# A change to a kernel

A Trainium2 kernel in raw Bass. Each change is traced through the code before it is run; then its result is given, and at the end why.

## The inputs

From the reference program:

~~~python
kernel_name = 'mk_decoder_preln_d1_seqx_r4_0ad0e3'
~~~

The reference program's inputs, by name, type and shape:

~~~text
x: float32 [8, 512, 256]
ctx_512: float32 [8, 512, 128]
L0_attn_W_qkv: float32 [768, 256]
L0_attn_b_qkv: float32 [768]
L0_attn_W_out: float32 [256, 256]
L0_attn_b_out: float32 [256]
L0_xattn_Wk: float32 [256, 256]
L0_xattn_bk: float32 [256]
L0_xattn_Wq: float32 [256, 256]
L0_xattn_bq: float32 [256]
L0_xattn_Wv: float32 [256, 256]
L0_xattn_bv: float32 [256]
L0_xattn_Wck: float32 [128, 256]
L0_xattn_bck: float32 [256]
L0_xattn_Wcq: float32 [256, 256]
L0_xattn_bcq: float32 [256]
L0_xattn_Wcv: float32 [128, 256]
L0_xattn_bcv: float32 [256]
L0_xattn_Wp: float32 [256, 256]
L0_xattn_bp: float32 [256]
L0_ffn_Wg: float32 [256, 16]
L0_ffn_w1: float32 [16, 256, 1024]
L0_ffn_w2: float32 [16, 1024, 256]
~~~

## The kernel

This version passes the check below. Parts that the changes do not touch are left out, as marked.

~~~python
from contextlib import ExitStack
import numpy as np
import concourse.bass as bass
from concourse import mybir
F32 = mybir.dt.float32
F16 = mybir.dt.float16
BF16 = mybir.dt.bfloat16
U32 = mybir.dt.uint32
ALU = mybir.AluOpType
ACT = mybir.ActivationFunctionType
AX_X = mybir.AxisListType.X
P = 128
NB, T, D, DC = 8, 512, 256, 128
H, HD = 16, 16
TT = T // P
FT = D // P
GH = 4
NG = H // GH
SLOTS = NG * TT * 2
S_UNITS = H * TT
RING_S = RING_K = 3
LEAD = 12
E, CAP, F = 16, NB * T // 16, 1024
FF = F // P
PART = 64
STACK = 3 * HD
MROWS = STACK + 2
PAIRS = H // 2
S_BANKS = ((1, 2), (0, 1), (2, 0)) * 10 + ((1, 2), (1, 0))
WSCALE = 16.0
MSCALE = 1024.0
SM_SCALE = HD ** -0.5
P_RING = 4
PACKED = 16 * 2 * FT
NO_ROW = 65536
NEG = -1e30
LN_EPS = 1e-5
def q_from(kind, kt):
    return kt * P if kind == "B" else 0
class Body:
    def __init__(self, kind, prev, nxt, nx2, n, dn=0, route=False):
        self.kind, self.prev, self.nxt, self.nx2, self.route = kind, prev, nxt, nx2, route
        self.parity = n % 2
        self.fin = prev if prev in ("A", "C") else None
        self.attn_slot = 16 if kind else 7
        self.ln_slot, self.norm_slot = (5, 9) if nx2 == "B" else (2, 6)
        self.load_slots = (6, 7, 8, 9, 11, 12, 15, 16) if kind else (2, 2, 3, 3, 4, 4, 5, 5)
        self.n, self.dn = n, dn
        self.base, self.stride, self.i = {}, {}, 0
    def at(self, sem, k=0):
        return self.base[sem] + self.i * self.stride.get(sem, 0) + k if self.stride.get(sem, 0) \
            else self.base[sem] + k
    def batch(self, ahead=0):
        n = self.n + ahead
        if n < NB:
            return n + self.dn * self.i if self.dn else n
        b = (n - NB) // 2
        return b + (self.dn // 2) * self.i if self.dn else b
# ... lines 59 to 100 left out
    def av(self, t):
        kind = self.kind if t >= 3 else self.prev
        if not kind:
            return None
        half = (t + 1) % 2
        unit = (t - 3 - half) % SLOTS
        first = q_from(kind, unit % 8 // 2)
        q0, q1 = max(first, half * T // 2), (half + 1) * T // 2
        return (t < 3, unit, q0, q1, q0 == first) if q0 < q1 else None
    def av_count(self, t):
        return sum(self.av(i) is not None for i in range(t + 1))
    def jobs(self):
        out = []
        if self.nxt:
            out += [(2, "v", 0), (4, "v", 1), (29, "negmax", 0)]
        if self.kind:
            out += [(5, "negmax", 1), (13, "negmax", 2), (21, "negmax", 3)]
        if self.nx2 == "A":
            out += [(6, "xT", 0), (7 if self.n < 0 else 8, "xT", 1)]
            out += [({-2: 9, -1: 17}[self.n] + 2 * j if self.n < 0 else 10 + 4 * j, "proj", j) for j in range(4)]
        if self.nx2 == "B":
            out += [(9, "xT", 0), (11, "xT", 1), (14, "proj", 0), (16, "proj", 1), (18, "proj", 2), (22, "proj", 3)]
        if self.nx2 == "C":
            out += [(7, "ctxT", 0), (9, "proj", 0), (11, "proj", 1), (14, "proj", 2), (17, "proj", 3)]
        if self.fin:
            out += [(23 + (self.nx2 == "B"), "out", 0), (27, "out", 1)] if self.kind else [(8, "out", 0), (9, "out", 1)]
        if self.route:
            out += [(19, "zT", 0), (20, "zT", 1), (22, "logits", 0), (25, "count", 0)]
        return sorted(out, key=lambda j: j[0])
    def freed(self, idx):
        if idx < 0:
            return ("rope_in" if self.n < 0 else "negmax_rows" if self.kind else "route_dve"), 0
        _, name, j = self.jobs()[idx]
        if name == "proj":
            return ("rope_in" if self.nx2 == "A" else "lo_out"), j + 1
        if name == "negmax":
            return "negmax_rows", (j if j else 4) if self.kind else 1
        return {"xT": ("xT_lo", j + 1), "ctxT": ("ctxT_lo", 1), "zT": ("zT_out", j + 1), "v": ("v_out", 2 * j + 2),
                "out": ("x_out", j + 1), "logits": ("route_dve", 2),
                "count": ("route_dve", 12)}[name]
ROUTE_STEPS = 18
LOADS = [(qk, hh, rows, kept) for qk, halves in ((0, ((0, 0, 1), (1, 0, 2))), (1, ((0, 0, 2), (2, 1, 1))))
# ... lines 143 to 170 left out
def stretches(eng, blocks):
    for times, bodies in blocks:
        if times == 1:
            for b in bodies:
                yield b
        else:
            with eng.Fori(0, times) as i:
                for b in bodies:
                    b.i = i
                    yield b
                    b.i = 0
def need(eng, sem, value):
    if not isinstance(value, int) or value > 0:
        eng.wait_ge(sem, value)
def build(nc, a):
    blocks, total = plan()
    ctx = ExitStack()
    with ctx:
        def sb(name, shape, dt):
            return ctx.enter_context(nc.sbuf_tensor(name, shape, dt))
        def sem(name):
            return ctx.enter_context(nc.semaphore(name))
        parts_dram = nc.dram_tensor("parts_scratch", [2, 2, 2, 2, HD, PAIRS * T], F16).ap()
        recip_dram = nc.dram_tensor("recip_scratch", [H, T], F32).ap()
        rows_dram = nc.dram_tensor("rows_scratch", [E * CAP, D], F32).ap()
        back_dram = nc.dram_tensor("back_scratch", [E * CAP, D + 2], F32).ap()
        psS = ctx.enter_context(nc.psum_tensor("psS", [P, RING_S, T], F32))
        psK = ctx.enter_context(nc.psum_tensor("psK", [P, RING_K, T], F32))
        psO = ctx.enter_context(nc.psum_tensor("psO", [P, T], F32))
        psM = ctx.enter_context(nc.psum_tensor("psM", [P, T], F32))
        X = sb("X", [P, NB, TT * D], F32)
# ... lines 202 to 204 left out
        V = sb("V", [P, 2, TT, H * 2 * HD], F32)
        parts = sb("parts", [P, 2, FT, 2, T], F16)
        xn = sb("xn", [P, TT, D], F32)
        xT = sb("xT", [P, 2, FT, T], F16)
        U = sb("U", [P, 2, T], F32)
# ... lines 210 to 227 left out
        ctxT = shared[:, 1536:2048].bitcast(F16).rearrange("p (a t) -> p a t", a=2)
        zT = shared[:, 2048:3072].rearrange("p (f t) -> p f t", f=FT)
        back = shared[:, 3072:3072 + TT * (D + 2)].rearrange("p (t d) -> p t d", t=TT)
# ... lines 231 to 252 left out
        scatter_to = sb("scatter_to", [P, TT], U32)
# ... lines 254 to 264 left out
        zeros = spare[:, 0:2048]
# ... lines 266 to 283 left out
        x0_in, x1_in, x_in, w_in, wqkv_in, bias_in, cst_in, w_hi, w_lo = (
            sem(n) for n in ("x0_in", "x1_in", "x_in", "w_in", "wqkv_in", "bias_in", "cst_in", "w_hi", "w_lo"))
        rows_zero, spare_set, stack_set, cst_set, v_ones, misc_set = (
            sem(n) for n in ("rows_zero", "spare_set", "stack_set", "cst_set", "v_ones", "misc_set"))
# ... lines 288 to 293 left out
        def s_unit(b, t, j):
            u = 2 * (t + LEAD) + j
            later = u >= S_UNITS
            return later, u % S_UNITS, 2 * t + j if b.kind else 2 * t + j - 2 * (SLOTS - LEAD)
        def pair_of(u):
            return u // 8, u % 8 // 2
        def has_s(b, later):
            return b.nxt if later else b.kind
        products = ((0, 0), (0, 1), (1, 0))
        def product(out, left, right, ks):
            steps = [(k, x, y) for k in ks for x, y in products]
            for k, x, y in steps:
                mm = nc.tensor.matmul(out, left(x, k), right(y, k), start=(k, x, y) == steps[0], stop=(k, x, y) == steps[-1])
            return mm
        def stack_of(parity, q_or_k):
            return stack[:, parity, q_or_k, :].rearrange("p (h t) -> p h t", h=PAIRS)
        def v_of(parity):
            return V[:, parity, :, :].rearrange("p k (h c) -> p k h c", h=H)
        def evacuated(b, t):
            if t == 2 and b.prev:
                return NG - 1
            return t // 8 - 1 if b.kind and t > 2 and t % 8 == 2 else None
        def expert_hi(act, e, c, loaded, which):
            src, dst, came, used, out = ((w1_sb[c], w1_parts[c], ew1_in[c], (hid_done, e * 4 - 4), w1_hi),
                                         (w2_sb[c], w2_parts[c], ew2_in[c], (y_done, e - 1), w2_hi))[which]
            act.wait_ge(came, loaded)
            need(act, *used)
            for k in range(2):
                n = src.shape[1] // 2
                o = nc.scalar.mul(dst[:, 0, n * k:n * (k + 1), :], src[:, n * k:n * (k + 1), :], WSCALE)
            o.then_inc(out, 1)
        block = ctx.enter_context(nc.Block())
        @block.sync
        def _(sp):
# ... lines 328 to 336 left out
            def load_rest():
                for n in range(2, NB):
                    sp.dma_start(X[:, n, :].rearrange("p (t d) -> p t d", t=TT),
                                 a["x"][n].rearrange("(t p) d -> p t d", p=P)).then_inc(x_in, 16)
            def load_weights():
                sp.dma_start(raw_o, a["W_out_T"].rearrange("(k p) n -> p k n", p=P)).then_inc(w_in, 16)
                for j, name in enumerate(("L0_xattn_Wq", "L0_xattn_Wk", "L0_xattn_Wv", "L0_xattn_Wcq")):
                    sp.dma_start(raw_x[:, j, :, :], a[name].rearrange("(k p) n -> p k n", p=P)).then_inc(w_in, 16)
                sp.dma_start(raw_c[:, 0, :], a["L0_xattn_Wck"]).then_inc(w_in, 16)
                sp.dma_start(raw_c[:, 1, :], a["L0_xattn_Wcv"]).then_inc(w_in, 16)
                sp.dma_start(raw_p, a["L0_xattn_Wp"].rearrange("(k p) n -> p k n", p=P)).then_inc(w_in, 16)
                sp.dma_start(wg[:, :, :], a["L0_ffn_Wg"].rearrange("(k p) n -> p k n", p=P)).then_inc(w_in, 16)
            rows_flat, back_flat = (d.rearrange("(p r) d -> p (r d)", p=P) for d in (rows_dram, back_dram))
            def clear(k):
                dst = rows_flat if k < 4 else back_flat
                n = 2048 if k < 8 else 64
                sp.dma_start(dst[:, 2048 * (k % 4 if k < 8 else 4):][:, 0:n], zeros[:, 0:n]).then_inc(rows_zero, 16)
            for b in stretches(sp, blocks):
                np_ = 1 - b.parity
                jobs = b.jobs()
                for t in range(SLOTS):
# ... lines 358 to 365 left out
                        for par in range(2):
                            for hh in range(2):
                                sp.dma_start(stack[PART * hh + STACK:PART * hh + MROWS, par, 1, :], mconst).then_inc(stack_set, 16)
                    if 1 <= b.n <= 5 and t in (19, 27) and 2 * b.n + t // 27 < 11:
                        sp.wait_ge(s["av_done"], b.at("av_done", b.av_count(t)))
                        clear(2 * b.n + t // 27 - 2)
                    if b.route and t == 14:
                        need(sp, s["x_out"], b.at("x_out", 2 if b.fin else 0))
                        gb = b.batch(-1) if b.kind is None else b.batch(-2)
                        sp.dma_start(a["out"][bass.ds(gb, 1)].rearrange("o (t p) d -> p (o t) d", p=P),
                                     X[:, bass.ds(gb, 1), :].rearrange("p o (t d) -> p (o t) d", t=TT)).then_inc(s["x_stored"], 16)
                    if t == 0 and b.nx2 == "C":
                        need(sp, s["ctxT_out"], b.at("ctxT_out"))
# ... lines 379 to 382 left out
                    for slot, name, g in jobs:
                        if name == "negmax" and t == slot:
                            sp.wait_ge(s["negmax_rows"], b.at("negmax_rows", g if b.kind and g else (4 if b.kind else 1)))
                            for part in range(2):
                                sp.dma_start(stack_of(b.parity if g else np_, 0)[STACK + part::PART, 2 * g:2 * g + 2, :],
                                             mrows[:, part, :]).then_inc(s[f"negmax_in_{g % 2}"], 16)
                    g = evacuated(b, t if t == 2 else t - 4)
                    if g is not None and t != 6:
# ... lines 391 to 408 left out
                    if b.nxt and t in b.load_slots:
                        sp.wait_ge(s["parts_stored"], b.at("parts_stored"))
                        if b.kind:
                            sp.wait_ge(s["av_done"], b.at("av_done", b.av_count(t)))
                        for i in [i for i, slot in enumerate(b.load_slots) if slot == t]:
                            qk, hh, at, (kept, n) = LOADS[i]
# ... lines 415 to 430 left out
                                sp.dma_start(parts_dram[b.parity, qk, ft, 1 - half if qk else half].rearrange("d (h t) -> h d t", h=PAIRS),
                                             parts[:, qk, ft, half, :]).then_inc(s["parts_stored"], 16)
                    if b.n == 23 and t == 16:
                        sp.wait_ge(rows_zero, 16 * 9)
                        for c in range(2):
                            sp.dma_start(w1_sb[c], a["L0_ffn_w1"][c].rearrange("(k p) f -> p k f", p=P)).then_inc(ew1_in[c], 16)
                            sp.dma_start(w2_sb[c], a["L0_ffn_w2"][c].rearrange("(k p) m -> p k m", p=P)).then_inc(ew2_in[c], 16)
            sp.wait_ge(s["scattered"], total["scattered"])
            def load_rows(e, c):
                sp.dma_start(rows_sb[c], rows_dram[bass.ds(e * CAP, CAP), :].rearrange("(s p) m -> p s m", p=P)
                             ).then_inc(rows_in[c], 16)
# ... lines 442 to 457 left out
        def _(pe):
            pe.wait_ge(cst_in, 16)
            pe.wait_ge(wqkv_in, 16 * 8)
            for b in stretches(pe, blocks):
# ... lines 462 to 468 left out
                for t in range(SLOTS):
# ... lines 470 to 485 left out
                    def maxima():
                        later, u, k = s_unit(b, t, 0)
                        kind = has_s(b, later)
                        if not kind:
                            return
                        par = np_ if later else b.parity
                        hp, qt = pair_of(u)
                        if later and u == 0:
                            if b.n in (-1, 0):
                                pe.wait_ge(stack_set, 16 * 4)
                            pe.wait_ge(s["stack_in"], b.at("stack_in", 16 * len(LOADS)))
                        need(pe, s["max_done"], b.at("max_done", k - 1))
                        n = (qt + 1) * P if kind == "B" else T
                        banks = S_BANKS[u // 2]
                        for hh in range(2):
                            rows = slice(PART * hh, PART * hh + STACK)
                            mm = nc.tensor.matmul(psS[:, banks[hh], 0:n], stack_of(par, 0)[rows, hp, qt * P:(qt + 1) * P],
                                                  stack_of(par, 1)[rows, hp, 0:n], start=True, stop=kind != "B",
                                                  skip_group_check=kind == "B")
                            if kind != "B":
                                mm.then_inc(s["scores_q"], 1)
                        if kind == "B":
                            for hh in range(2):
                                rows = slice(PART * hh, PART * (hh + 1))
                                nc.tensor.matmul(psS[:, banks[hh], n - P:n], unit_a[rows, :], mask_q[rows, :], start=False,
                                                 stop=False, skip_group_check=True)
                            for hh in range(2):
                                rows = slice(PART * hh, PART * (hh + 1))
                                mm = nc.tensor.matmul(psS[:, banks[hh], n - PART:n], unit_b[rows, :], mask_q[rows, 0:PART],
                                                      start=False, stop=True, skip_group_check=True)
                                mm.then_inc(s["scores_q"], 1)
                    def exponents():
                        if not b.kind:
                            return
                        g, kt, w = t // 8, t % 8 // 2, 2 * t
                        if t % 8 == 0:
                            pe.wait_ge(s[f"negmax_in_{g % 2}"], b.at(f"negmax_in_{g % 2}", (0, 32, 32, 64)[g]))
                        need(pe, s["exp_done"], b.at("exp_done", w - 1))
                        q0 = q_from(b.kind, kt)
                        hp = 2 * g + t % 2
                        banks = S_BANKS[t]
                        for hh in range(2):
                            rows = slice(PART * hh, PART * hh + MROWS)
                            mm = nc.tensor.matmul(psK[:, banks[hh], q0:T], stack_of(b.parity, 1)[rows, hp, kt * P:(kt + 1) * P],
                                                  stack_of(b.parity, 0)[rows, hp, q0:T],
                                                  start=True, stop=b.kind != "B", skip_group_check=b.kind == "B")
                            if b.kind != "B":
                                mm.then_inc(s["scores_k"], 1)
                        if b.kind == "B":
                            for hh in range(2):
                                rows = slice(PART * hh, PART * (hh + 1))
                                nc.tensor.matmul(psK[:, banks[hh], q0:q0 + PART], unit_a[rows, :], mask_k[rows, PART:P], start=False,
                                                 stop=False, skip_group_check=True)
                            for hh in range(2):
                                rows = slice(PART * hh, PART * (hh + 1))
                                mm = nc.tensor.matmul(psK[:, banks[hh], q0:q0 + P], unit_b[rows, :], mask_k[rows, :], start=False,
                                                      stop=True, skip_group_check=True)
                                mm.then_inc(s["scores_k"], 1)
                    maxima()
                    exponents()
                    for idx, (slot, name, j) in enumerate(jobs):
                        if slot != t:
                            continue
                        freed = b.freed(idx - 1)
                        need(pe, s[freed[0]], b.at(*freed))
                        if name == "xT" or name == "zT":
                            route = name == "zT"
                            ln_no = int(b.nx2 in ("A", "B")) + 1 if route else 1
# ... lines 554 to 559 left out
                                mm = nc.tensor.transpose(psM[:, tt * P:(tt + 1) * P], ctx_sb[:, tt, :], ident)
                        elif name == "proj":
                            ft, qk = j // 2, j % 2
                            if j == 0 and b.nx2 != "C":
                                pe.wait_ge(s["xT_lo"], b.at("xT_lo", 2))
                                if b.n < 0:
                                    pe.wait_ge(w_lo, 1)
# ... lines 567 to 570 left out
                            else:
                                def w(x, k):
                                    if b.nx2 == "A":
                                        return wqkv[:, x, k, qk * D + ft * P:qk * D + (ft + 1) * P]
                                    return wx[:, 3 if b.nx2 == "C" else qk, x, k, ft * P:(ft + 1) * P]
                                mm = product(psM[:, :], w, lambda y, k: xT[:, y, k, :], range(FT))
                        elif name == "v":
                            for i in range(2):
                                tt = 2 * j + i
                                out = psM[:, i * D:(i + 1) * D]
                                if b.nxt == "C":
# ... lines 582 to 587 left out
                        elif name == "negmax":
                            k = j if b.kind and j else (4 if b.kind else 1)
                            g = j if b.kind else 0
                            pe.wait_ge(s["max_done"], b.at("max_done", 2 * (8 * ((j or 4) - 1) + 4) if b.kind else 16))
                            mm = nc.tensor.transpose(psM[0:TT * GH, 0:P], negmax[:, g % 2, :], ident)
                        elif name == "out":
                            pe.wait_ge(s["attn_out"], b.at("attn_out", 1))
                            w = wo1 if b.fin == "A" else wp
                            for i in range(2):
                                tt = 2 * j + i
                                mm = product(psM[:, i * D:(i + 1) * D], lambda x, k: attn[:, x, k, tt * P:(tt + 1) * P],
                                             lambda y, k: w[:, y, k, :], range(FT))
                        elif name == "logits":
                            pe.wait_ge(s["zT_out"], b.at("zT_out", 2))
                            pe.wait_ge(w_in, 16 * 9)
                            for tt in range(TT):
                                for k in range(FT):
                                    mm = nc.tensor.matmul(psM[:, tt * E:(tt + 1) * E], zT[:, k, tt * P:(tt + 1) * P],
                                                          wg[:, k, :], start=k == 0, stop=k == FT - 1)
# ... lines 607 to 610 left out
                                    w = tri if o == tt else ones_bf[:, :]
                                    mm = nc.tensor.matmul(psM[:, tt * E:(tt + 1) * E], w, onehot[:, o * E:(o + 1) * E],
                                                          start=o == 0, stop=o == min(tt, TT - 1))
                        mm.then_inc(s["jobs_done"], 1)
            pe.wait_ge(s["route_dve"], total["route_dve"])
            pe.wait_ge(s["av_out"], total["av_out"])
            def transpose_rows(c, loaded, free):
                pe.wait_ge(rows_in[c], loaded)
                need(pe, rows_lo, free)
                for m in range(FT):
                    for st in range(2):
                        mm = nc.tensor.transpose(psR[c][:, m * CAP + st * P:m * CAP + (st + 1) * P],
                                                 rows_sb[c][:, st, m * P:(m + 1) * P], ident)
                mm.then_inc(rowsT_done, 1)
            def hidden(e, c):
                pe.wait_ge(w1_lo, e + 1)
                pe.wait_ge(rows_lo, e + 1)
                for f2 in range(FF // 2):
                    need(pe, hid_lo, e * 4 + f2 - 3)
                    for i in range(2):
                        f = 2 * f2 + i
                        mm = product(psH[f2][:, i * CAP:(i + 1) * CAP], lambda x, k: w1_parts[c][:, x, k, f * P:(f + 1) * P],
                                     lambda y, k: rowsT[c][:, y, k, :], range(FT))
                    mm.then_inc(hid_done, 1)
            def output(e, c, free):
                pe.wait_ge(w2_lo, e + 1)
                pe.wait_ge(hid_lo, e * 4 + 4)
                need(pe, y_out, free)
                for st in range(2):
                    mm = product(psY[c][:, st * D:(st + 1) * D], lambda x, f: hT[c][:, x, f, st * P:(st + 1) * P],
                                 lambda y, f: w2_parts[c][:, y, f, :], range(FF))
                mm.then_inc(y_done, 1)
# ... lines 643 to 748 left out
            def rows_high(e, c):
                act.wait_ge(rowsT_done, e + 1)
                need(act, hid_done, e * 4 - 4)
                nc.scalar.copy(rowsT[c][:, 0, :, :], psR[c].rearrange("p (m s) -> p m s", m=FT)).then_inc(rows_hi, 1)
            def relu_high(e, c, f2):
                act.wait_ge(hid_done, e * 4 + f2 + 1)
                if f2 == 0:
                    need(act, y_done, e - 1)
                nc.scalar.activation(hT[c][:, 0, 2 * f2:2 * f2 + 2, :], psH[f2].rearrange("p (f s) -> p f s", f=2), ACT.Relu
                                     ).then_inc(hid_hi, 1)
            def step(e, c, loaded, ahead=True):
                relu_high(e, c, 0)
                if ahead:
                    expert_hi(act, e + 1, 1 - c, loaded, 0)
                for f2 in range(1, 4):
                    relu_high(e, c, f2)
                if ahead:
                    rows_high(e + 1, 1 - c)
                    expert_hi(act, e + 1, 1 - c, loaded, 1)
# ... lines 768 to 778 left out
        def _(dve):
# ... lines 780 to 782 left out
            def expert_lo(e, c, which):
                src, dst, hi, out = ((w1_sb[c], w1_parts[c], w1_hi, w1_lo), (w2_sb[c], w2_parts[c], w2_hi, w2_lo))[which]
                dve.wait_ge(hi, e + 1)
                nc.vector.scalar_tensor_tensor(out=dst[:, 1, :, :], in0=src, scalar=WSCALE, in1=dst[:, 0, :, :],
                                               op0=ALU.mult, op1=ALU.subtract).then_inc(out, 1)
            def split_low(high, low, k):
                dve.wait_ge(w_hi, k)
                nc.vector.scalar_tensor_tensor(out=low[0], in0=low[1], scalar=WSCALE, in1=high[0],
                                               op0=ALU.mult, op1=ALU.subtract).then_inc(w_lo, 1)
# ... lines 792 to 820 left out
            for b in stretches(dve, blocks):
# ... lines 822 to 824 left out
                for t in range(SLOTS):
# ... lines 826 to 889 left out
                    for idx, (slot, name, j) in enumerate(jobs):
# ... lines 891 to 922 left out
                        elif name == "out":
                            dve.wait_ge(s["jobs_done"], done)
                            need(dve, s["x_bias"], b.at("x_bias", 0))
                            xs = X[:, bass.ds(b.batch(-1), 1), 2 * j * D:2 * (j + 1) * D].rearrange("p o d -> p (o d)")
                            nc.vector.scalar_tensor_tensor(out=xs, in0=psM[:, :], scalar=1.0 / WSCALE, in1=xs,
                                                           op0=ALU.mult, op1=ALU.add).then_inc(s["x_out"], 1)
                    if b.route:
                        layernorm(b, b.batch(-1) if b.kind is None else b.batch(-2), t, 12, ln + 1)
                        def chain(ins, k):
                            ins.then_inc(s["route_dve"], 1)
                            dve.wait_ge(s["route_dve"], b.at("route_dve", k))
                        def wide(j):
                            return rt[:, j, :].rearrange("p (t e) -> p t e", e=E)
                        def over(j):
                            return rs[:, j, :, None].to_broadcast([P, TT, E])
                        gb = b.batch(-1) if b.kind is None else b.batch(-2)
                        idx = [i for i, job in enumerate(jobs) if job[1] == "logits"][0]
                        if t == 22:
                            dve.wait_ge(s["jobs_done"], b.at("jobs_done", idx + 1))
                            logits = psM[:, 0:TT * E].rearrange("p (t e) -> p t e", e=E)
                            chain(nc.vector.tensor_reduce(rs[:, 0, :], logits, AX_X, ALU.max), 1)
                            chain(nc.vector.tensor_tensor(wide(0), logits, over(0), ALU.subtract), 2)
                        if t == 23:
                            dve.wait_ge(s["route_exp"], b.at("route_exp", 1))
                            chain(nc.vector.tensor_reduce(rs[:, 1, :], wide(1), AX_X, ALU.add), 3)
                            chain(nc.vector.reciprocal(rs[:, 2, :], rs[:, 1, :]), 4)
# ... lines 949 to 953 left out
                            chain(nc.vector.tensor_reduce(rs[:, 4, :], wide(4), AX_X, ALU.min), 9)
                            chain(nc.vector.tensor_tensor(wide(5), wide(4), over(4), ALU.is_equal), 10)
                            nc.vector.tensor_copy(onehot[:, :], rt[:, 5, :]).then_inc(s["onehot_out"], 1)
                        if t == 25:
                            dve.wait_ge(s["jobs_done"], b.at("jobs_done", idx + 2))
                            before = psM[:, 0:TT * E].rearrange("p (t e) -> p t e", e=E)
                            chain(nc.vector.tensor_tensor(wide(0), before, filled[:, None, :].to_broadcast([P, TT, E]), ALU.add), 11)
                            chain(nc.vector.tensor_tensor(filled[:, :], psM[:, TT * E:(TT + 1) * E], filled[:, :], ALU.add), 12)
# ... lines 962 to 974 left out
            def rows_low(e, c):
                dve.wait_ge(rows_hi, e + 1)
                nc.vector.tensor_tensor(rowsT[c][:, 1, :, :], psR[c].rearrange("p (m s) -> p m s", m=FT), rowsT[c][:, 0, :, :],
                                        ALU.subtract).then_inc(rows_lo, 1)
            def relu_low(e, c, split=False):
                for f2 in range(FF // 2):
                    if split and f2 == 1:
                        expert_lo(e + 1, 1 - c, 0)
                    dve.wait_ge(hid_hi, e * 4 + f2 + 1)
                    nc.vector.scalar_tensor_tensor(out=hT[c][:, 1, 2 * f2:2 * f2 + 2, :], in0=psH[f2].rearrange("p (f s) -> p f s", f=2),
                                                   scalar=0.0, in1=hT[c][:, 0, 2 * f2:2 * f2 + 2, :],
                                                   op0=ALU.max, op1=ALU.subtract).then_inc(hid_lo, 1)
            def result(e, c, loaded, put):
                dve.wait_ge(back_in[c], loaded)
                dve.wait_ge(y_done, e + 1)
                need(dve, put_done[c], put)
                nc.vector.tensor_scalar(put_to[:, c, :], back_sb[c][:, :, D + 1], -1.0, float(NO_ROW), ALU.mult, ALU.add)
                for st in range(2):
                    o = nc.vector.scalar_tensor_tensor(out=eo_sb[c][:, st, :], in0=psY[c][:, st * D:(st + 1) * D],
                                                       scalar=back_sb[c][:, st, D:D + 1], in1=back_sb[c][:, st, 0:D],
                                                       op0=ALU.mult, op1=ALU.add)
                o.then_inc(y_out, 1)
            def step(e, c, loaded, put):
                relu_low(e, c, split=True)
                rows_low(e + 1, 1 - c)
                result(e - 1, 1 - c, loaded, put)
                expert_lo(e + 1, 1 - c, 1)
# ... lines 1002 to 1013 left out
        def _(pool):
# ... lines 1015 to 1019 left out
            def rstd_of(b, k):
                need(pool, s["ln_var"], b.at("ln_var", k))
                nc.gpsimd.tensor_tensor(rstd[:, :], lnt[:, 6, :], minus_half[:, :], ALU.pow).then_inc(s["ln_rstd"], 1)
            for b in stretches(pool, blocks):
                jobs = b.jobs()
                ln = int(b.nx2 in ("A", "B"))
                for t in range(SLOTS):
# ... lines 1027 to 1039 left out
                        nc.gpsimd.tensor_tensor(attn_b if b.prev == "B" else recipB[:, :, :], packed[:, :, :],
                                                recipB[:, :, :], ALU.mult).then_inc(s["attn_mul"], 1)
# ... lines 1042 to 1049 left out
                    for slot, name, j in jobs:
                        if name == "proj" and b.nx2 == "A":
                            if t == slot + 1:
                                pool.wait_ge(s["rope_in"], b.at("rope_in", j + 1))
                                if j > 1 or b.n < 0:
                                    need(pool, s["rope_out"], b.at("rope_out", j - 1))
                                nc.gpsimd.tensor_tensor(rope_c[:, j % 2, :], rope_x[:, j % 2, :], rope_cs[:, 0, :], ALU.mult
                                                        ).then_inc(s["rope_cos"], 1)
                                pool.wait_ge(s["rope_cos"], b.at("rope_cos", j + 1))
                                pool.wait_ge(s[f"swap_in_{j % 2}"], b.at(f"swap_in_{j % 2}", 32 * (j // 2 + 1)))
                                nc.gpsimd.tensor_tensor(rope_s[:, j % 2, :], rope_s[:, j % 2, :], rope_cs[:, 1, :], ALU.mult
                                                        ).then_inc(s["rope_sin"], 1)
                                pool.wait_ge(s["rope_sin"], b.at("rope_sin", j + 1))
                                nc.gpsimd.tensor_tensor(rope_s[:, j % 2, :], rope_s[:, j % 2, :], rope_c[:, j % 2, :], ALU.add
                                                        ).then_inc(s["rope_out"], 1)
                            if t == slot + (5 if b.n < 0 else 7):
                                pool.wait_ge(s["hi_out"], b.at("hi_out", j + 1))
                                nc.gpsimd.tensor_tensor(parts[:, j % 2, j // 2, 1, :], rope_s[:, j % 2, :], parts[:, j % 2, j // 2, 0, :],
                                                        ALU.subtract).then_inc(s["lo_out"], 1)
# ... lines 1069 to 1073 left out
                        gb = b.batch(-1) if b.kind is None else b.batch(-2)
                        nc.gpsimd.tensor_copy(back[:, :, 0:D], X[:, bass.ds(gb, 1), :].rearrange("p o (t d) -> p (o t) d", t=TT)
                                              ).then_inc(s["back_set"], 1)
                    if b.route and t == 28:
                        pool.wait_ge(s["index_out"], b.at("index_out", 1))
                        nc.gpsimd.tensor_tensor(back[:, :, D], rs[:, 3, :], gate_scale[:, :], ALU.mult).then_inc(s["gate_set"], 1)
                        pool.wait_ge(rows_zero, 16 * 9)
                        pool.wait_ge(s["gate_set"], b.at("gate_set", 1))
                        for tt in range(TT):
                            nc.gpsimd.indirect_dma_start(
                                out=rows_dram[:, :], out_offset=bass.IndirectOffsetOnAxis(ap=scatter_to[:, tt:tt + 1], axis=0),
                                in_=xn[:, tt, :], in_offset=None, bounds_check=E * CAP - 1, oob_is_err=False
                            ).then_inc(s["scattered"], 16)
                        for tt in range(TT):
                            nc.gpsimd.indirect_dma_start(
                                out=back_dram[:, :], out_offset=bass.IndirectOffsetOnAxis(ap=scatter_to[:, tt:tt + 1], axis=0),
                                in_=back[:, tt, :], in_offset=None, bounds_check=E * CAP - 1, oob_is_err=False
                            ).then_inc(s["back_scattered"], 16)
            out_rows_dram = a["out"].rearrange("n t d -> (n t) d")
            def load_back(e):
                nc.gpsimd.dma_start(back_sb[e % 2], back_dram[e * CAP:(e + 1) * CAP, :].rearrange("(s p) m -> p s m", p=P)
                                    ).then_inc(back_in[e % 2], 16)
            pool.wait_ge(s["back_scattered"], total["back_scattered"])
            pool.wait_ge(s["av_out"], total["av_out"])
            for e in range(2):
                load_back(e)
            pool.wait_ge(s["x_stored"], total["x_stored"])
            for e in range(E):
                c = e % 2
                pool.wait_ge(y_out, e + 1)
                if e + 2 < E:
                    load_back(e + 2)
# ... lines 1106 to 1110 left out
def _constants():
# ... lines 1112 to 1115 left out
    before = (i[:, None] < i[None, :]).astype(np.float32)
    number = np.tile(np.arange(E, dtype=np.float32), (P, TT))
# ... lines 1118 to 1125 left out
def kernel(**inputs):
# ... lines 1127 to 1141 left out
    for name, v in arrays.items():
        feed[f"in_{name}_dram"] = v
        aps[name] = nc.dram_tensor(f"in_{name}_dram", v.shape, _mybir.dt.from_np(v.dtype), kind="ExternalInput").ap()
    aps["out"] = nc.dram_tensor("out_0_dram", (NB, T, D), _mybir.dt.from_np(_np.dtype("float32")), kind="ExternalOutput").ap()
# ... lines 1146 to 1149 left out
~~~

## The check

Each version is built for the chip and then run in the instruction-level simulator with its race detector on. The run must end, and the outputs must be finite and agree with the reference within bounds. A version can fail by a data race, a semaphore race, a deadlock, NaN or inf, wrong values, a read of memory that it has not written, or a refusal by the build. The simulator fills memory that was never written with NaN and refuses most reads of bytes that still belong to an earlier tile.

## Change 1, to the kernel above

~~~diff
--- before.py
+++ after.py
@@ -31,6 +31,7 @@
 MSCALE = 1024.0
 SM_SCALE = HD ** -0.5
 P_RING = 4
+FILL_SLOTS = (18, 20, 22, 24, 26, 28)
 PACKED = 16 * 2 * FT
 NO_ROW = 65536
 NEG = -1e30
@@ -43,7 +44,9 @@
         self.parity = n % 2
         self.fin = prev if prev in ("A", "C") else None
         self.attn_slot = 16 if kind else 7
-        self.ln_slot, self.norm_slot = (5, 9) if nx2 == "B" else (2, 6)
+        self.ln_slot, self.norm_slot = 2, (9 if nx2 == "B" else 6)
+        self.logits_slot, self.count_slot = (20, 23) if kind else (22, 25)
+        self.scatter_slots = (25, 26, 27, 28, 29, 30, 31, 31) if kind else (28,) * 8
         self.load_slots = (6, 7, 8, 9, 11, 12, 15, 16) if kind else (2, 2, 3, 3, 4, 4, 5, 5)
         self.n, self.dn = n, dn
         self.base, self.stride, self.i = {}, {}, 0
@@ -115,18 +118,25 @@
             out += [(2, "v", 0), (4, "v", 1), (29, "negmax", 0)]
         if self.kind:
             out += [(5, "negmax", 1), (13, "negmax", 2), (21, "negmax", 3)]
+        if self.nx2 in ("A", "B"):
+            out += [(6, "xT", 0), (7 if self.n < 0 else 8, "xT", 1)]
         if self.nx2 == "A":
-            out += [(6, "xT", 0), (7 if self.n < 0 else 8, "xT", 1)]
-            out += [({-2: 9, -1: 17}[self.n] + 2 * j if self.n < 0 else 10 + 4 * j, "proj", j) for j in range(4)]
+            out += [({-2: 9, -1: 17}[self.n] + 2 * j if self.n < 0 else 11 + 4 * j, "proj", j) for j in range(4)]
         if self.nx2 == "B":
-            out += [(9, "xT", 0), (11, "xT", 1), (14, "proj", 0), (16, "proj", 1), (18, "proj", 2), (22, "proj", 3)]
+            out += [((11, 15, 18, 23)[j], "proj", j) for j in range(4)]
         if self.nx2 == "C":
-            out += [(7, "ctxT", 0), (9, "proj", 0), (11, "proj", 1), (14, "proj", 2), (17, "proj", 3)]
+            out += [(6, "ctxT", 0), (9, "proj", 0), (11, "proj", 1), (15, "proj", 2), (25 if self.route else 17, "proj", 3)]
         if self.fin:
-            out += [(23 + (self.nx2 == "B"), "out", 0), (27, "out", 1)] if self.kind else [(8, "out", 0), (9, "out", 1)]
+            first = 24 if self.nx2 in ("C", None) else 25 if self.nx2 == "A" else 26
+            out += [(first, "out", 0), (28 if self.nx2 in ("A", "B") else 27, "out", 1)] if self.kind else [(8, "out", 0), (9, "out", 1)]
         if self.route:
-            out += [(19, "zT", 0), (20, "zT", 1), (22, "logits", 0), (25, "count", 0)]
+            first = 17 if self.kind else 19
+            out += [(first, "zT", 0), (first + 1, "zT", 1), (self.logits_slot, "logits", 0), (self.count_slot, "count", 0)]
         return sorted(out, key=lambda j: j[0])
+    def parted(self, name, j):
+        if not self.kind or name not in ("v", "out", "proj", "logits"):
+            return False
+        return name != "proj" or not (self.nx2 == "C" and j % 2 == 1)
     def freed(self, idx):
         if idx < 0:
             return ("rope_in" if self.n < 0 else "negmax_rows" if self.kind else "route_dve"), 0
@@ -300,9 +310,9 @@
         def has_s(b, later):
             return b.nxt if later else b.kind
         products = ((0, 0), (0, 1), (1, 0))
-        def product(out, left, right, ks):
+        def product(out, left, right, ks, part=slice(None)):
             steps = [(k, x, y) for k in ks for x, y in products]
-            for k, x, y in steps:
+            for k, x, y in steps[part]:
                 mm = nc.tensor.matmul(out, left(x, k), right(y, k), start=(k, x, y) == steps[0], stop=(k, x, y) == steps[-1])
             return mm
         def stack_of(parity, q_or_k):
@@ -348,9 +358,9 @@
                 sp.dma_start(wg[:, :, :], a["L0_ffn_Wg"].rearrange("(k p) n -> p k n", p=P)).then_inc(w_in, 16)
             rows_flat, back_flat = (d.rearrange("(p r) d -> p (r d)", p=P) for d in (rows_dram, back_dram))
             def clear(k):
-                dst = rows_flat if k < 4 else back_flat
-                n = 2048 if k < 8 else 64
-                sp.dma_start(dst[:, 2048 * (k % 4 if k < 8 else 4):][:, 0:n], zeros[:, 0:n]).then_inc(rows_zero, 16)
+                dst = rows_flat if k < 16 else back_flat
+                n = 512 if k < 32 else 64
+                sp.dma_start(dst[:, 512 * (k % 16 if k < 32 else 16):][:, 0:n], zeros[:, 0:n]).then_inc(rows_zero, 16)
             for b in stretches(sp, blocks):
                 np_ = 1 - b.parity
                 jobs = b.jobs()
@@ -366,9 +376,9 @@
                         for par in range(2):
                             for hh in range(2):
                                 sp.dma_start(stack[PART * hh + STACK:PART * hh + MROWS, par, 1, :], mconst).then_inc(stack_set, 16)
-                    if 1 <= b.n <= 5 and t in (19, 27) and 2 * b.n + t // 27 < 11:
+                    if 0 <= b.n <= 5 and t in FILL_SLOTS and 6 * b.n + FILL_SLOTS.index(t) < 33:
                         sp.wait_ge(s["av_done"], b.at("av_done", b.av_count(t)))
-                        clear(2 * b.n + t // 27 - 2)
+                        clear(6 * b.n + FILL_SLOTS.index(t))
                     if b.route and t == 14:
                         need(sp, s["x_out"], b.at("x_out", 2 if b.fin else 0))
                         gb = b.batch(-1) if b.kind is None else b.batch(-2)
@@ -431,7 +441,7 @@
                                 sp.dma_start(parts_dram[b.parity, qk, ft, 1 - half if qk else half].rearrange("d (h t) -> h d t", h=PAIRS),
                                              parts[:, qk, ft, half, :]).then_inc(s["parts_stored"], 16)
                     if b.n == 23 and t == 16:
-                        sp.wait_ge(rows_zero, 16 * 9)
+                        sp.wait_ge(rows_zero, 16 * 33)
                         for c in range(2):
                             sp.dma_start(w1_sb[c], a["L0_ffn_w1"][c].rearrange("(k p) f -> p k f", p=P)).then_inc(ew1_in[c], 16)
                             sp.dma_start(w2_sb[c], a["L0_ffn_w2"][c].rearrange("(k p) m -> p k m", p=P)).then_inc(ew2_in[c], 16)
@@ -544,10 +554,13 @@
                     maxima()
                     exponents()
                     for idx, (slot, name, j) in enumerate(jobs):
-                        if slot != t:
+                        parted = b.parted(name, j)
+                        if t not in (slot - int(parted), slot):
                             continue
-                        freed = b.freed(idx - 1)
-                        need(pe, s[freed[0]], b.at(*freed))
+                        begins, ends = t == slot - int(parted), t == slot
+                        if begins:
+                            freed = b.freed(idx - 1)
+                            need(pe, s[freed[0]], b.at(*freed))
                         if name == "xT" or name == "zT":
                             route = name == "zT"
                             ln_no = int(b.nx2 in ("A", "B")) + 1 if route else 1
@@ -560,7 +573,7 @@
                                 mm = nc.tensor.transpose(psM[:, tt * P:(tt + 1) * P], ctx_sb[:, tt, :], ident)
                         elif name == "proj":
                             ft, qk = j // 2, j % 2
-                            if j == 0 and b.nx2 != "C":
+                            if j == 0 and b.nx2 != "C" and begins:
                                 pe.wait_ge(s["xT_lo"], b.at("xT_lo", 2))
                                 if b.n < 0:
                                     pe.wait_ge(w_lo, 1)
@@ -573,9 +586,10 @@
                                     if b.nx2 == "A":
                                         return wqkv[:, x, k, qk * D + ft * P:qk * D + (ft + 1) * P]
                                     return wx[:, 3 if b.nx2 == "C" else qk, x, k, ft * P:(ft + 1) * P]
-                                mm = product(psM[:, :], w, lambda y, k: xT[:, y, k, :], range(FT))
+                                mm = product(psM[:, :], w, lambda y, k: xT[:, y, k, :], range(FT),
+                                             slice(0 if begins else 3, 6 if ends else 3))
                         elif name == "v":
-                            for i in range(2):
+                            for i in range(0 if begins else 1, 2 if ends else 1):
                                 tt = 2 * j + i
                                 out = psM[:, i * D:(i + 1) * D]
                                 if b.nxt == "C":
@@ -591,16 +605,18 @@
                             pe.wait_ge(s["max_done"], b.at("max_done", 2 * (8 * ((j or 4) - 1) + 4) if b.kind else 16))
                             mm = nc.tensor.transpose(psM[0:TT * GH, 0:P], negmax[:, g % 2, :], ident)
                         elif name == "out":
-                            pe.wait_ge(s["attn_out"], b.at("attn_out", 1))
+                            if begins:
+                                pe.wait_ge(s["attn_out"], b.at("attn_out", 1))
                             w = wo1 if b.fin == "A" else wp
-                            for i in range(2):
+                            for i in range(0 if begins else 1, 2 if ends else 1):
                                 tt = 2 * j + i
                                 mm = product(psM[:, i * D:(i + 1) * D], lambda x, k: attn[:, x, k, tt * P:(tt + 1) * P],
                                              lambda y, k: w[:, y, k, :], range(FT))
                         elif name == "logits":
-                            pe.wait_ge(s["zT_out"], b.at("zT_out", 2))
-                            pe.wait_ge(w_in, 16 * 9)
-                            for tt in range(TT):
+                            if begins:
+                                pe.wait_ge(s["zT_out"], b.at("zT_out", 2))
+                                pe.wait_ge(w_in, 16 * 9)
+                            for tt in range(0 if begins else 2, TT if ends else 2):
                                 for k in range(FT):
                                     mm = nc.tensor.matmul(psM[:, tt * E:(tt + 1) * E], zT[:, k, tt * P:(tt + 1) * P],
                                                           wg[:, k, :], start=k == 0, stop=k == FT - 1)
@@ -611,7 +627,8 @@
                                     w = tri if o == tt else ones_bf[:, :]
                                     mm = nc.tensor.matmul(psM[:, tt * E:(tt + 1) * E], w, onehot[:, o * E:(o + 1) * E],
                                                           start=o == 0, stop=o == min(tt, TT - 1))
-                        mm.then_inc(s["jobs_done"], 1)
+                        if ends:
+                            mm.then_inc(s["jobs_done"], 1)
             pe.wait_ge(s["route_dve"], total["route_dve"])
             pe.wait_ge(s["av_out"], total["av_out"])
             def transpose_rows(c, loaded, free):
@@ -937,12 +954,12 @@
                             return rs[:, j, :, None].to_broadcast([P, TT, E])
                         gb = b.batch(-1) if b.kind is None else b.batch(-2)
                         idx = [i for i, job in enumerate(jobs) if job[1] == "logits"][0]
-                        if t == 22:
+                        if t == b.logits_slot:
                             dve.wait_ge(s["jobs_done"], b.at("jobs_done", idx + 1))
                             logits = psM[:, 0:TT * E].rearrange("p (t e) -> p t e", e=E)
                             chain(nc.vector.tensor_reduce(rs[:, 0, :], logits, AX_X, ALU.max), 1)
                             chain(nc.vector.tensor_tensor(wide(0), logits, over(0), ALU.subtract), 2)
-                        if t == 23:
+                        if t == b.logits_slot + 1:
                             dve.wait_ge(s["route_exp"], b.at("route_exp", 1))
                             chain(nc.vector.tensor_reduce(rs[:, 1, :], wide(1), AX_X, ALU.add), 3)
                             chain(nc.vector.reciprocal(rs[:, 2, :], rs[:, 1, :]), 4)
@@ -954,8 +971,9 @@
                             chain(nc.vector.tensor_reduce(rs[:, 4, :], wide(4), AX_X, ALU.min), 9)
                             chain(nc.vector.tensor_tensor(wide(5), wide(4), over(4), ALU.is_equal), 10)
                             nc.vector.tensor_copy(onehot[:, :], rt[:, 5, :]).then_inc(s["onehot_out"], 1)
-                        if t == 25:
-                            dve.wait_ge(s["jobs_done"], b.at("jobs_done", idx + 2))
+                        if t == b.count_slot:
+                            done = [i for i, job in enumerate(jobs) if job[1] == "count"][0] + 1
+                            dve.wait_ge(s["jobs_done"], b.at("jobs_done", done))
                             before = psM[:, 0:TT * E].rearrange("p (t e) -> p t e", e=E)
                             chain(nc.vector.tensor_tensor(wide(0), before, filled[:, None, :].to_broadcast([P, TT, E]), ALU.add), 11)
                             chain(nc.vector.tensor_tensor(filled[:, :], psM[:, TT * E:(TT + 1) * E], filled[:, :], ALU.add), 12)
@@ -1074,21 +1092,22 @@
                         gb = b.batch(-1) if b.kind is None else b.batch(-2)
                         nc.gpsimd.tensor_copy(back[:, :, 0:D], X[:, bass.ds(gb, 1), :].rearrange("p o (t d) -> p (o t) d", t=TT)
                                               ).then_inc(s["back_set"], 1)
-                    if b.route and t == 28:
+                    if b.route and t == b.scatter_slots[0]:
                         pool.wait_ge(s["index_out"], b.at("index_out", 1))
                         nc.gpsimd.tensor_tensor(back[:, :, D], rs[:, 3, :], gate_scale[:, :], ALU.mult).then_inc(s["gate_set"], 1)
-                        pool.wait_ge(rows_zero, 16 * 9)
+                        pool.wait_ge(rows_zero, 16 * 33)
                         pool.wait_ge(s["gate_set"], b.at("gate_set", 1))
-                        for tt in range(TT):
+                    if b.route:
+                        for part in [i for i, slot in enumerate(b.scatter_slots) if slot == t]:
+                            if b.kind:
+                                pool.wait_ge(s["av_done"], b.at("av_done", b.av_count(t)))
+                            tt = part % TT
+                            to, rows, done = ((rows_dram, xn, s["scattered"]) if part < TT else
+                                              (back_dram, back, s["back_scattered"]))
                             nc.gpsimd.indirect_dma_start(
-                                out=rows_dram[:, :], out_offset=bass.IndirectOffsetOnAxis(ap=scatter_to[:, tt:tt + 1], axis=0),
-                                in_=xn[:, tt, :], in_offset=None, bounds_check=E * CAP - 1, oob_is_err=False
-                            ).then_inc(s["scattered"], 16)
-                        for tt in range(TT):
-                            nc.gpsimd.indirect_dma_start(
-                                out=back_dram[:, :], out_offset=bass.IndirectOffsetOnAxis(ap=scatter_to[:, tt:tt + 1], axis=0),
-                                in_=back[:, tt, :], in_offset=None, bounds_check=E * CAP - 1, oob_is_err=False
-                            ).then_inc(s["back_scattered"], 16)
+                                out=to[:, :], out_offset=bass.IndirectOffsetOnAxis(ap=scatter_to[:, tt:tt + 1], axis=0),
+                                in_=rows[:, tt, :], in_offset=None, bounds_check=E * CAP - 1, oob_is_err=False
+                            ).then_inc(done, 16)
             out_rows_dram = a["out"].rearrange("n t d -> (n t) d")
             def load_back(e):
                 nc.gpsimd.dma_start(back_sb[e % 2], back_dram[e * CAP:(e + 1) * CAP, :].rearrange("(s p) m -> p s m", p=P)
~~~

### Trace

1. The hunks, in order.
 - Constants: `FILL_SLOTS` is added.
 - Body: `ln_slot` for B goes 5 to 2, `norm_slot` stays 9 for B and 6 otherwise. New `logits_slot`, `count_slot`, `scatter_slots`.
 - `jobs()`: slots of xT, proj, ctxT, out, zT, logits and count move. `parted` is added.
 - `product` takes `part`.
 - `clear(k)`: 33 DMAs instead of 9, issued in bodies 0 to 5, sem `rows_zero`, source `zeros`.
 - SP wait on `rows_zero` becomes 16*33.
 - PE: a parted job runs in two slots on bank psM, and `jobs_done` is incremented only at `ends`.
 - DVE: routing steps follow the new slots and the count index is searched.
 - Pool: the eight scatters spread over slots, paced by `av_done`.

2. Clears. `rows_dram` has 16*256 = 4096 rows of 256, so 8192 elements per partition, and `back_dram` has 4096*258/128 = 8256. k = 0..15 writes columns 0 to 8191 of rows in pieces of 512. k = 16..31 has `k % 16` = 0..15, so 0 to 8191 of back. k = 32 starts at 512*16 = 8192 with n = 64 and ends at 8256. Issue: body 0 gives 0..5, body 4 gives 24..29, body 5 gives 30, 31, 32 and then 33 fails `< 33`. That is 33 DMAs, 528 increments, and both waits ask for 16*33 = 528. Every wait needs the full total, so no partial count can be met by a mixture.

3. Is `zeros` written when body 0 slot 18 reads it? The first clear used to be body 1 slot 19. The memset and SP's wait on `spare_set` are in left-out lines, so this stays unsettled. `zeros[:, 0:512]` lies in the span the passing version already read. SP at b.n = 23 still waits for all clears before the expert loads.

4. Which jobs share a body? Route in a kind body uses `batch(-2)`. The C layer of batch 0 is body 9, its `out` runs in body 10, so the routing body would be 11: kind C, prev B, nx2 C, no `fin`. `plan` is left out, but the new `25 if self.route` fits. The list is then v 2, v 4, negmax 5, ctxT 6, proj 9, 11, negmax 13, proj 15, zT 17, 18, logits 20, negmax 21, count 23, proj 25, negmax 29. All slots are distinct.

5. Can a job that begins at slot-1 enter psM before its predecessor? Logits begins at 19, its predecessor zT1 ran at 18, and it waits `zT_out` 2. Proj 2 begins at 14 after negmax 13. In an A body with fin the list is v 2, 4, negmax 5, xT 6, 8, proj 11, negmax 13, proj 15, 19, negmax 21, proj 23, out 25, 28, negmax 29. Proj 3 begins at 22, after negmax 21, and waits `negmax_rows` first. Out 1 begins at 27 after out 0 at 25. In a B body: proj 11, 15, 18, 23, out 26, 28. Out 0 begins at 25, out 1 at 27, neither meets a neighbour. Where one job ends and the next begins in the same slot, the loop over `idx` keeps them in order.

6. Accumulation across the pause. `product` has steps of length 6. Slice 0:3 carries `start` on steps[0], slice 3:6 carries `stop` on steps[-1], and `steps[part]` does not alter the comparison. Between the halves PE works in psS, psK and psO. The Trainium skill's PSUM page says a first matmul's flag clears bits only in its own bank and quadrants, so psM keeps its bits. For v and out, group i=0 is complete before i=1 starts. Logits split as tt 0,1 then 2,3, each group whole. For nx2 C with odd j another branch runs in left-out lines; `parted` returns False there, so it is not issued twice.

7. `mm` and the increments. A parted job increments `jobs_done` once, at the slot where the old one did. With kind None `parted` is False, so begins and ends are both true and the prologue behaves as before. The waits moved under `begins` still precede both halves on the in-order PE stream.

8. DVE routing. PE logits at 20, DVE at t == 20 waits its index and chains to `route_dve` 2. Negmax 3 at 21 has `freed` = `route_dve` 2, so psM is read out before it is overwritten. Count is no longer idx+2, since negmax 3 lies between; the diff searches for it: logits index 10, negmax 11, count 12, so 13. Proj 3 at 25 waits `route_dve` 12, after both reads of the count result.

9. Does `route_exp` still come? DVE now waits for it at 21. ACT's slot lines are left out and no hunk touches them. If ACT did it at slot 22, it would still need PE's scores for 21 and 22; PE at 22 needs `max_done` of slot 21. Whether DVE issues that before the routing block is in left-out lines. No cycle follows from the printed lines.

10. B's LayerNorm moves to slot 2 and its xT to 6, while `norm_slot` remains 9. If `norm_slot` gated the write of `xn`, PE would wait at 6 for slot 9. The route call `layernorm(b, ..., t, 12, ln + 1)` passes only a starting slot, and zT at 17 sits 5 after 12 while xT sits 4 after 2. So the stages appear relative to the start, and `norm_slot` may belong to the attention normalisation. `layernorm` is left out. The input X of that batch was finished bodies earlier.

11. Old xT readers: v at 2 and 4 reads xT on PE before the transposes at 6 in the same stream. DVE and ACT write xT only after that job's increment.

12. Pool scatters. Slots 25..28 issue rows 0..3, slots 29, 30, 31, 31 issue back 0..3: still 64 increments on each semaphore. `index_out`, `rows_zero` and `gate_set` are awaited at 25, before all. The added `av_done` wait is on PE progress at the same t. PE at 25..31 needs DVE for psM, and pool's own earlier slots are done, so it closes unless an unseen job of pool at the same slot is needed. `rs`, `scatter_to` and `xn` now stay read slightly later; the next body's LayerNorm at 2 must wait on `scattered`, a wait the old slot-28 issue needed too, though left out.

13. A's proj 3 at 23 gives pool's low part at 30, inside 31. The store of `parts` has its slot in left-out lines; it must fit by 31.

14. Weighing. Printed counts, columns, bank order and job order all agree. The riskiest new access is the half-finished psM group across a slot; the `begins` wait on `freed(idx - 1)` and the single `jobs_done` at `ends` close it. What remains rests on unseen lines: `zeros` in body 0, ACT's exp slot, B's norm. The forecast is a pass with moderate confidence.

Verdict before the run: it passes the check (chance of passing: 70 in 100).

### Result

The version passed the check. It also gave the right result on a Trainium2 chip.

## Why change 1 passed

A near version produced NaN or inf:

~~~text
NonfiniteError: back_scratch has 25856 nan elements, 39.14728682170542%
~~~

From that version to this one (the hunks that bear on the fault; 2 others are left out):

~~~diff
--- before.py
+++ after.py
@@ -356,11 +357,9 @@
                 sp.dma_start(raw_p, a["L0_xattn_Wp"].rearrange("(k p) n -> p k n", p=P)).then_inc(w_in, 16)
                 sp.dma_start(wg[:, :, :], a["L0_ffn_Wg"].rearrange("(k p) n -> p k n", p=P)).then_inc(w_in, 16)
-            rows_flat = rows_dram.rearrange("(p r) d -> p (r d)", p=P)
+            rows_flat, back_flat = (d.rearrange("(p r) d -> p (r d)", p=P) for d in (rows_dram, back_dram))
             def clear(k):
-                sp.dma_start(rows_flat[:, 512 * k:512 * (k + 1)], zeros[:, 0:512]).then_inc(rows_zero, 16)
-            def clear_index():
-                with nc.allow_non_contiguous_dma("the index column alone, once"):
-                    sp.dma_start(back_dram.rearrange("(p r) d -> p r d", p=P)[:, :, D:D + 2],
-                                 zeros[:, 0:64].rearrange("p (r d) -> p r d", d=2)).then_inc(rows_zero, 16)
+                dst = rows_flat if k < 16 else back_flat
+                n = 512 if k < 32 else 64
+                sp.dma_start(dst[:, 512 * (k % 16 if k < 32 else 16):][:, 0:n], zeros[:, 0:n]).then_inc(rows_zero, 16)
             for b in stretches(sp, blocks):
                 np_ = 1 - b.parity
@@ -378,10 +377,7 @@
                             for hh in range(2):
                                 sp.dma_start(stack[PART * hh + STACK:PART * hh + MROWS, par, 1, :], mconst).then_inc(stack_set, 16)
-                    if 1 <= b.n <= 4 and t in (18, 20, 24, 26):
+                    if 0 <= b.n <= 5 and t in FILL_SLOTS and 6 * b.n + FILL_SLOTS.index(t) < 33:
                         sp.wait_ge(s["av_done"], b.at("av_done", b.av_count(t)))
-                        clear(4 * (b.n - 1) + (18, 20, 24, 26).index(t))
-                    if b.n == 5 and t == 18:
-                        sp.wait_ge(s["av_done"], b.at("av_done", b.av_count(t)))
-                        clear_index()
+                        clear(6 * b.n + FILL_SLOTS.index(t))
                     if b.route and t == 14:
                         need(sp, s["x_out"], b.at("x_out", 2 if b.fin else 0))
@@ -1100,5 +1096,5 @@
                         pool.wait_ge(s["index_out"], b.at("index_out", 1))
                         nc.gpsimd.tensor_tensor(back[:, :, D], rs[:, 3, :], gate_scale[:, :], ALU.mult).then_inc(s["gate_set"], 1)
-                        pool.wait_ge(rows_zero, 16 * 17)
+                        pool.wait_ge(rows_zero, 16 * 33)
                         pool.wait_ge(s["gate_set"], b.at("gate_set", 1))
                     if b.route:
~~~

The version holds because `clear(k)` still writes every element of `back_dram`. With `dst = rows_flat if k < 16 else back_flat`, k = 16..31 covers columns 0 to 8191 and k = 32 covers 8192 to 8255. That is all 4096*258/128 = 8256 columns per partition.

The scatters fill only the rows that `scatter_to` names, yet `load_back` later reads whole blocks of `CAP` = 256 rows. The near version cleared only `[:, :, D:D + 2]`, so columns 0 to 255 of an unfilled row stayed unwritten. The message fits exactly: 25856 / 39.14728682170542% is 66048 = 256*258, one block. 25856 = 101*256 is consistent with 101 unfilled rows whose last two columns were zero. The message names neither the expert nor the instruction; `load_back` is the likely reader.

Order also holds. Bodies 0 to 4 issue 30 clears and body 5 issues 3, so Pool's `pool.wait_ge(rows_zero, 16 * 33)` waits for all 528 before any scatter. The deciding rule is the check's: the simulator fills memory that was never written with NaN.

On a chip, not run, the near version would likely be harmless. A zero index gives `put_to` = 65536, beyond the 4096 output rows, though the put itself is left out.

The trace in hindsight. Step 2 decided it: its columns, 33 DMAs and 528 increments recount correctly. It did not say why the data columns of `back` need clearing, and step 14 ranked the psM pause highest instead.

Step 7 is false in "at the slot where the old one did": in kind bodies logits ends at 20, formerly 22. Step 12 is false in "`rs`, `scatter_to` and `xn` now stay read slightly later". Pool reads `rs` at 25, formerly 28, and the last `xn` scatter is still issued at 28; only `scatter_to` and `back` are read later, to 31.

Steps 3, 4, 9, 10, 11, 12 and 13 lean on left-out lines or a guess. The pass shows that none of those doubts makes this version fail the check.

To carry over. When a change re-cuts the clearing of a scratch tensor that is scattered sparsely but read back in whole blocks, add up the cleared columns against the full row width, and check that the wait before the scatters counts every clear.
